# A change to a kernel

A Trainium2 kernel in Tile. Each change is traced through the code before it is run; then its result is given, and at the end why.

## The inputs

From the reference program:

~~~python
kernel_name = 'mk_cond_seq_d1_seqx_r2_4bd396'
~~~

The reference program's inputs, by name, type and shape:

~~~text
x: float32 [8, 1024, 512]
cond_1024: float32 [8, 512]
L0_cond_Wqkv: float32 [512, 1536]
L0_cond_Wproj: float32 [512, 512]
L0_cond_bproj: float32 [512]
L0_cond_W1: float32 [512, 2048]
L0_cond_b1: float32 [2048]
L0_cond_W2: float32 [2048, 512]
L0_cond_b2: float32 [512]
L0_cond_g1: float32 [512]
L0_cond_be1: float32 [512]
L0_cond_g2: float32 [512]
L0_cond_be2: float32 [512]
L0_cond_Wada: float32 [512, 3072]
L0_cond_bada: float32 [3072]
~~~

## The kernel

This version passes the check below. Parts that the changes do not touch are left out, as marked.

~~~python
from contextlib import ExitStack
import concourse.bass as bass
import concourse.tile as tile
from concourse import mybir
from concourse.bass import ts
from concourse.masks import make_causal_mask, make_identity
from concourse._compat import with_exitstack
F32 = mybir.dt.float32
BF16 = mybir.dt.bfloat16
AF = mybir.ActivationFunctionType
ALU = mybir.AluOpType
AX = mybir.AxisListType
# ... lines 13 to 36 left out
):
    nc = tc.nc
    B, T, D = x.shape
    HD = W1.shape[1]
    P = 128
    hd = D // H
    scale = float(hd) ** -0.5
    TB = 512
    NTT = TB // P
    NHALF = T // TB
    NC = D // P
# ... lines 48 to 50 left out
    NQ = HD // D
    HB = D // 2
    RING = 9
    const = ctx.enter_context(tc.tile_pool(name="const", bufs=1))
    wp = ctx.enter_context(tc.tile_pool(name="wp", bufs=RING))
    kvp = ctx.enter_context(tc.tile_pool(name="kvp", bufs=3))
    act = ctx.enter_context(tc.tile_pool(name="act", bufs=2))
    xrp = ctx.enter_context(tc.tile_pool(name="xrp", bufs=1))
    pp = ctx.enter_context(tc.tile_pool(name="pp", bufs=1))
    rowp = ctx.enter_context(tc.tile_pool(name="rowp", bufs=1))
    tmp = ctx.enter_context(tc.tile_pool(name="tmp", bufs=2))
    small = ctx.enter_context(tc.tile_pool(name="small", bufs=2))
    kept = ctx.enter_context(tc.tile_pool(name="kept", bufs=1, space=bass.MemoryType.DRAM))
    ps_st = ctx.enter_context(tc.tile_pool(name="ps_st", bufs=1, space=PSUM))
    ps_po = ctx.enter_context(tc.tile_pool(name="ps_po", bufs=1, space=PSUM))
    ps_l = ctx.enter_context(tc.tile_pool(name="ps_l", bufs=1, space=PSUM))
    ctx.enter_context(tc.manual_schedule())
    blocks = [(b, h) for b in range(B) for h in range(NHALF)]
    NB = len(blocks)
    now = {"PE": 0.0, "DVE": 0.0, "ACT": 0.0, "POOL": 0.0}
    written, left = {}, {}
    shape = [None]
    pool_spans = []
    NEVER = float("inf")
# ... lines 75 to 78 left out
    def due(reads=(), writes=()):
        t = 0.0
        for k in reads:
            t = max(t, written.get(k, 0.0))
        for k in writes:
            t = max(t, left.get(k, 0.0))
        return t
    def note(engine, ns, reads=(), writes=(), port=False):
        start = max(now[engine], due(reads, writes))
# ... lines 88 to 90 left out
        now[engine] = end
# ... lines 92 to 94 left out
        for k in reads:
            left[k] = max(left.get(k, 0.0), end + SYNC)
        for k in writes:
            written[k] = end + SYNC
        return end
    def note_pe(ns, form, reads=(), writes=()):
        now["PE"] = max(now["PE"], due(reads, writes))
        if shape[0] != form:
            shape[0] = form
            now["PE"] += SWITCH
        note("PE", ns, reads)
        spent[0] += ns
        for k in writes:
            written[k] = now["PE"] + PIPE
# ... lines 109 to 116 left out
    def sooner(reads, writes, dve, act):
        t = due(reads, writes)
        return "DVE" if max(now["DVE"], t) + dve <= max(now["ACT"], t) + act else "ACT"
    margin = [1500]
    def either(out, a, b, op, reads, writes):
# ... lines 122 to 126 left out
        if max(now["DVE"], t) + on_dve + margin[0] < max(now["POOL"], t) + on_pool:
# ... lines 128 to 135 left out
    def bank_at():
        free = [left.get(("l", i), 0.0) for i in range(3) if not live[i]]
        return min(free, default=NEVER)
    def lin_bank():
        i = min(
            (i for i in range(3) if not live[i]),
            key=lambda i: left.get(("l", i), 0.0),
# ... lines 143 to 145 left out
    def copy_out(dst, bank, src, writes=(), last=True):
        key = ("l", bank)
        if sooner([key], writes, 690, 585) == "DVE":
            nc.vector.tensor_copy(dst, src)
            note("DVE", 690, [key], writes)
        else:
            nc.scalar.copy(dst, src)
            note_act(585, None, [key], writes)
        live[bank] = not last
    def combine_out(out, bank, src, other, reads=(), writes=(), op=ALU.add, last=True):
        nc.vector.tensor_tensor(out, src, other, op)
        note("DVE", 690, [("l", bank), *reads], writes)
        live[bank] = not last
    def matmul(ps, lhsT, rhs, start, stop, reads=(), bank=None):
        for j in range(HPG):
            r = slice(j * hd, (j + 1) * hd)
            nc.tensor.matmul(
                ps[r, :], lhsT[:, r], rhs, start=start, stop=stop, skip_group_check=True
            )
        n = 1
        for d in rhs.shape[1:]:
            n *= d
        note_pe(2 * COLUMN * n, "columns", reads, [] if bank is None else [("l", bank)])
    MM = 853
    TR = 108
    def rows_of(w, i, k):
        r0 = (i * NC + k) * P
        return w[r0 : r0 + P, :]
    def quarter(w, i, kh, fh):
        r0, f0 = kh * HB, i * D + fh * HB
        if w is W2:
            r0, f0 = kh * (HD // 2) + i * HB, fh * HB
        return w[r0 : r0 + HB, f0 : f0 + HB].rearrange("(k p) n -> p k n", p=P)
    def mlp_steps(n):
        return [("u", n, i) for i in range(NQ)] + [("d", n, part) for part in range(4)]
    plan = {
        -1: [("mod", 1), ("turn",), ("mod", 0), ("sums", "k", 0), ("at", 0)]
        + [("load_xa", 1), ("sums", "q", 0), ("k", 0), ("norm_a", 1), ("q", 0), ("columns",)]
        + [("sums", "v", 0), ("at", 1), ("v", 0)],
# ... lines 185 to 217 stand in the diff
    def source_of(step):
        kind = step[0]
        if kind == "u":
            return W1, step[-1]
        if kind == "proj":
            return Wproj, 0
        return column_source[kind]
    ORDER = ("A11", "A12", "S2", "S1", "S3", "S4", "A22")
    DOWN_ORDER = (("A11", "S1"), ("S4", "A12"), ("S2",), ("S3", "A22"))
    AT = {"A11": (0, 0), "A12": (1, 0), "A22": (1, 1)}
    FULL = {"A11": (0, 0), "A12": (1, 0), "A21": (0, 1), "A22": (1, 1)}
    RAW = ((0, 0), (1, 0), (0, 1), (1, 1))
    GATES = {"a": (2, bproj), "m": (5, None)}
    def raw_step(step):
        return step[0] in ("k", "q", "v") and step[1] == 0
    def pieces_of(step):
        kind = step[0]
        if kind == "mod" and step[1] < 2:
            return []
        if kind == "mod":
            return [(Wada, step[1], kh, fh) for kh, fh in RAW]
        if kind == "gates":
            return [(Wada, GATES[step[1]][0], kh, fh) for kh, fh in RAW]
        if kind == "beside":
            return pieces_of(step[1])
        if kind == "proj" and step[1] not in plain_proj:
            return [(Wproj, 0, *AT[a]) if a in AT else (Wproj, 0, a) for a in ORDER]
        if kind == "proj":
            return [(Wproj, 0, k) for k in range(NC)]
        if kind == "d":
            return [
                (W2, i, *AT[a]) if a in AT else (W2, i, a)
                for a in DOWN_ORDER[step[2]]
                for i in range(NQ)
# ... lines 252 to 260 left out
    order = [at for w in range(-1, NB + 1) for step in plan[w] for at in pieces_of(step)]
    costs = {"at": 16 * TR, "mt": 16 * TR, "gates": 4 * MM, "mod": 4 * MM}
    costs["at"] = 0
    costs.update({kind: 14 * MM for kind in ("k", "q", "v", "u", "proj")})
    def planned_time(w):
        parts = sum(8 * MM * len(DOWN_ORDER[step[2]]) for step in plan[w] if step[0] == "d")
        return parts + sum(costs.get(step[0], 0) for step in plan[w])
    ring, used, taken = [], set(), [0]
    queue_free = [0.0]
    def fetch(upto=NEVER):
        while len(ring) < min(len(order), upto) and (len(ring) < RING or len(ring) - RING in used):
# ... lines 272 to 276 left out
            w = wp.tile([P, D], F32, tag="w", name=f"w_{i}")
            if len(at) == 4:
                nc.sync.dma_start(w.rearrange("p (k n) -> p k n", n=HB), quarter(*at))
            elif is_sum:
# ... lines 281 to 284 left out
            queue_free[0] = max(queue_free[0], now["PE"]) + 450
# ... lines 286 to 303 left out
    def row_tile(name):
        return tmp.tile([P, NTT, D], F32, tag="hat", name=name, bufs=1)
    def load_x(n):
        b, h = blocks[n]
# ... lines 308 to 321 left out
    for i in (1, 0):
        ada[i] = act.tile([P, NC, TB], F32, tag="hT", name=f"ada_{i}", bufs=NQ)
        for kh in range(2):
            nc.sync.dma_start(
                ada[i][:, 2 * kh : 2 * kh + 2, :],
                Wada[kh * HB : (kh + 1) * HB, i * D : (i + 1) * D].rearrange("(k p) n -> p k n", p=P),
            )
    cond_act = tmp.tile([P, TB], F32, tag="top", name="cond_act", bufs=1)[:B, :]
# ... lines 330 to 334 left out
    for some in row_sets:
        count = sum(n for _, n in some)
# ... lines 337 to 377 left out
    def modulation(i):
        at = [] if i in ada else take(4)
# ... lines 380 to 398 left out
        flat = small.tile([P, P], F32, tag="flat", name=f"flat_{i}", bufs=1)
# ... lines 400 to 407 left out
        if i in NORMS:
# ... lines 409 to 413 left out
            nc.vector.scalar_tensor_tensor(gain, grown, 1.0, spread(o_g), ALU.add, ALU.mult)
            nc.vector.scalar_tensor_tensor(shift, grown, 1.0, spread(o_b), ALU.add, ALU.mult)
            nc.vector.tensor_tensor(shift, shift, spread(O_BADA + shift_at * NC), ALU.add)
# ... lines 417 to 427 left out
    def gates(kind):
        i, bias = GATES[kind]
        at = take(4)
        part = {kf: halves(j) for kf, j in zip(RAW, at)}
        b_gate = tmp.tile([P, D], F32, tag="y", name=f"b_gate_{kind}")[:B, :]
        nc.sync.dma_start(b_gate, bada[i * D : (i + 1) * D].unsqueeze(0).to_broadcast([B, D]))
        if bias is not None:
            b_out = tmp.tile([P, D], F32, tag="y", name=f"b_out_{kind}")[:B, :]
            nc.sync.dma_start(b_out, bias.unsqueeze(0).to_broadcast([B, D]))
# ... lines 437 to 455 left out
        for name, row in made:
            kept_rows[name] = kept.tile([B, D], F32, tag=f"kept_{name}", name=f"kept_{name}")
            nc.sync.dma_start(kept_rows[name], row)
    def gate_broadcasts(b, kind):
        for name in [name for name in (f"g{kind}", f"gb{kind}") if name in kept_rows]:
            row = rowp.tile([P, D], F32, tag=f"row{name}", name=f"row_{name}_{b}")
            nc.sync.dma_start(row, kept_rows[name][b : b + 1, :].to_broadcast([P, D]))
# ... lines 463 to 465 left out
        at = sum(1 for other in jobs if other[2]) if first else len(jobs)
        jobs.insert(at, (job, reads, first))
    def run_jobs(everything=False):
        while jobs and (
            everything or (now["DVE"] <= now["PE"] and due(jobs[0][1]) <= now["PE"])
# ... lines 471 to 473 left out
    def run_transfers(everything=False):
        while transfers and (
            everything or max(queue_free[0], transfers[0][0]) <= now["PE"]
        ):
            ready, transfer = transfers.pop(0)
            queue_free[0] = max(queue_free[0], now["PE"], ready) + 700
            transfer()
    pool_jobs = []
    def run_pool_jobs(everything=False):
        while pool_jobs and (
            everything or (now["POOL"] <= now["PE"] and due(pool_jobs[0][1]) <= now["PE"])
# ... lines 485 to 493 left out
    def run_excursions(limit=None):
        n = len(excursions) if limit is None else min(limit, len(excursions))
        for _ in range(n):
            excursions.pop(0)[0]()
    def hurry():
        while jobs and due(jobs[0][1]) <= now["PE"] + 500:
            jobs.pop(0)[0]()
        while excursions and due(excursions[0][1]) <= now["PE"] + 500:
            excursions.pop(0)[0]()
    hats, last_rows = {}, []
    def normalize(tiles, key, sources):
        for t in range(NTT):
            written["hat", key, t] = NEVER
# ... lines 507 to 510 left out
        def statistics(t):
            st = small.tile([P, nc.vector.BN_STATS_DIM], F32, tag="st", name=f"st_{key}_{t}")
# ... lines 513 to 525 left out
        def apply():
            rows = row_tile(f"xh_{key}") if key[0] == "m" else None
            for t, xt in enumerate(tiles):
                xh = xt if rows is None else rows[:, t, :]
                if key == "a0" and t % 2:
                    nc.vector.tensor_scalar(
                        xh, xt, rstd[:, t : t + 1], offset[:, t : t + 1], ALU.mult, ALU.add
# ... lines 533 to 543 left out
    def normalize_tile(xt, key, t, source):
        mv = small.tile([P, 2], F32, tag="mv1", name=f"mv_{key}_{t}")
        rstd = small.tile([P, 1], F32, tag="rstd1", name=f"rstd_{key}_{t}")
        offset = small.tile([P, 1], F32, tag="offset1", name=f"offset_{key}_{t}")
        st = small.tile([P, nc.vector.BN_STATS_DIM], F32, tag="st", name=f"st_{key}_{t}")
# ... lines 549 to 555 left out
        written["hat", key, t] = NEVER
# ... lines 557 to 575 left out
    def turn_rows(key, tiles, xm):
        squares = xm.rearrange("p c (j r) -> p (c j) r", r=P)
        there = kept.tile([D, TB], F32, tag=f"turned_{int(key[1:]) % 2}", name=f"turned_{key}")
        def turn(t):
# ... lines 580 to 583 left out
            if t == NTT - 1:
                ready = now["DVE"] + SYNC
                for a in range(P // SQ):
                    transfers.append((ready, lambda a=a: put(a)))
                transfers.append((ready + 5000, get))
# ... lines 589 to 593 left out
        def get():
            nc.sync.dma_start(xm, there.rearrange("(c p) n -> p c n", p=P))
            written["spread", key] = queue_free[0] + 5000
        written["spread", key] = NEVER
        for t in range(NTT):
            add_job(lambda t=t: turn(t), [("hat", key, t)])
    def modulated(key, gain, shift, b, guards):
        for t in ("B11", "B21", "B22", "T1", "T2", "T3", "T4"):
            written[key, t] = NEVER
# ... lines 603 to 619 left out
        at = {t: (key, t) for t in part}
# ... lines 621 to 624 left out
        for c in range(NC):
# ... lines 626 to 629 left out
            elif turned is None:
# ... lines 631 to 641 left out
            writes = [at["B11"], at["T1"]] if c < 2 else [at["B21"], at["B22"]]
            cost = 500 if rows_turned else 770
            on_dve = sooner([held], writes, cost, 780) == "DVE" if turned is None else c % 2
            if on_dve:
                nc.vector.tensor_scalar(
                    xm[:, c, :], from_ps, gain[:, c, b : b + 1], shift[:, c, b : b + 1],
                    ALU.mult, ALU.add,
                )
                note("DVE", cost, [held], writes, port=rows_turned)
            else:
                nc.scalar.activation(
                    xm[:, c, :], from_ps, AF.Identity,
                    bias=shift[:, c, b : b + 1], scale=gain[:, c, b : b + 1],
                )
                note_act(780, None, [held], writes)
            if turned is None and not rows_turned:
                live[bank] = False
            if c == 1:
                nc.vector.tensor_tensor(part["T1"], part["T1"], part["B11"], ALU.subtract)
                note("DVE", 700, [at["B11"], at["T1"]], [at["T1"]], port=True)
        nc.vector.tensor_tensor(part["T2"], part["B22"], part["T1"], ALU.subtract)
        note("DVE", 700, [at["B22"], at["T1"]], [at["T2"]], port=True)
        for out, a, b in (("T3", "T2", "B11"), ("T4", "B21", "T2")):
            if turned is None:
                either(part[out], part[a], part[b], ALU.subtract, [at[a], at[b]], [at[out]])
            else:
                nc.vector.tensor_tensor(part[out], part[a], part[b], ALU.subtract)
                note("DVE", 700, [at[a], at[b]], [at[out]], port=True)
    def accumulate(pairs, reads=(), close=True):
        yield reads, [BANK]
        bank = lin_bank()
        for i, (lhsT, rhs) in enumerate(pairs):
            if i:
                yield [], []
# ... lines 676 to 682 stand in the diff
    LABEL = {id(Wqkv): "qkv", id(W1): "up", id(W2): "down", id(Wproj): "proj"}
    def keep(w, i, a, piece):
        at = kept.tile([P, D], F32, tag=f"kept_{LABEL[id(w)]}_{i}_{a}", name=f"kept_{LABEL[id(w)]}_{i}_{a}")
        kept_sums[id(w), i, a] = at
        nc.sync.dma_start(at, piece)
    def weight_sums(step, part):
        w, i = source_of(step)
        stage = act.tile([P, NC, TB], F32, tag="hT", name=f"sums_{step[0]}_{i}", bufs=NQ)
        got = {"A11": part[0, 0], "A12": part[1, 0], "A21": part[0, 1], "A22": part[1, 1]}
        for j, (out, a, b, op) in enumerate(SUMS):
            got[out] = stage[:, j, :].rearrange("p (k n) -> p k n", n=HB)
            nc.gpsimd.tensor_tensor(got[out], got[a], got[b], op)
            keys = [("sums", *step, x) for x in (a, b)]
            note("POOL", 1290, keys, [("sums", *step, out)])
            keep(w, i, out, stage[:, j, :])
        return got
    IN_PLACE = (("A22", "A21", "A22", ALU.add, "S1"), ("A21", "A11", "A21", ALU.subtract, "S3"),
                ("A11", "A22", "A11", ALU.subtract, "S2"), ("A12", "A12", "A11", ALU.subtract, "S4"))
    def preparation():
        todo = [(Wproj, 0)] + [(w, i) for w in (W1, W2) for i in range(NQ)]
        loaded = []
        def load(w, i):
            stage = act.tile([P, NC, TB], F32, tag="hT", name=f"prep_{LABEL[id(w)]}_{i}", bufs=NQ)
            got = {}
            for j, kf in enumerate(RAW):
                a = next(a for a in ("A11", "A12", "A21", "A22") if FULL[a] == kf)
                got[a] = stage[:, j, :]
                nc.sync.dma_start(got[a].rearrange("p (k n) -> p k n", n=HB), quarter(w, i, *kf))
            loaded.append((w, i, got, now["PE"] + 12000))
        load(*todo.pop(0))
        while loaded:
            if todo:
                load(*todo.pop(0))
            w, i, got, ready = loaded.pop(0)
            if (w is W2, i) == (True, 0):
                written["prepared up"] = 0.0
# ... lines 719 to 724 left out
    def run_preparation(everything=False):
        while prepared[0] is not None:
            if not everything and (
                now["PE"] < prepared[0][1] or min(now["POOL"], now["DVE"]) > now["PE"]
# ... lines 729 to 732 left out
            except StopIteration:
                prepared[0] = None
                written["prepared"] = 0.0
    summed = {}
    def sum_weights(step):
        at = take(4)
# ... lines 739 to 743 left out
    def strassen(step, x, dest, target, row, done, put=None, after={}):
        name = "_".join(map(str, step))
# ... lines 746 to 753 left out
        def product(a, t, bank=None):
            start = bank is None
            reads = [(x, t)] + ([("sums", *step, a)] if raw and a[0] == "S" else [])
            for i in range(2):
                for k in range(2):
                    if i + k:
                        yield [], []
                    elif start:
# ... lines 762 to 780 left out
        def place(f, t, bank, other=None, reads=(), last=True):
            if put is not None:
                put(f, t, bank, blocks_of(bank), other, reads, last)
            elif other is None:
# ... lines 785 to 787 left out
        def partial(kind):
            return tmp.tile([P, 2, HB], F32, tag=kind, name=f"{kind}_{name}", bufs=1)
        k1, k2, k4 = "p1", "u2", "u4"
        a = yield from product("A11", "B11")
        p1 = partial("p1")
        copy_out(p1, a, blocks_of(a), [k1], last=False)
        before = tail_key[0]
        early = written.get(before, 0.0) == NEVER
        if early:
            a = yield from product("A12", "B21", a)
            place(0, 0, a)
        b = yield from product("S2", "T2")
        if written.get(before, 0.0) == NEVER:
            yield [before], []
        u2 = partial("u2")
        combine_out(u2, b, blocks_of(b), p1, [k1], [k2])
        if not early:
            a = yield from product("A12", "B21", a)
            place(0, 0, a)
        c = yield from product("S1", "T1")
        u4 = partial("u4")
        combine_out(u4, c, blocks_of(c), u2, [k2], [k4], last=False)
        d = yield from product("S3", "T3")
        place(1, 1, d, u4, [k4], last=False)
        key = ("tail", *step)
        def tail():
            yield from product("S4", "B22", c)
            place(0, 1, c, u2, [k2])
            yield from product("A22", "T4", d)
            place(1, 0, d, u2, [k2])
            if raw:
                release(*at)
            written[key] = 0.0
            done()
# ... lines 822 to 830 stand in the diff
            f"a{n}",
            lambda f, t: dst[:, half(f, 2), half(t, HB)],
            (tag, n),
            False,
            done,
        )
    def project_v(step):
        n = step[1]
        yield [("free for v", n)], []
        def valued_now():
            valued.add(n)
            written["v done", n] = 0.0
        v = kvp.tile([P, NTT, D], F32, tag="v", name=f"v_{n}", bufs=2)
        vs[n] = v
        yield from strassen(
            step,
            f"a{n}",
            lambda f, t: v[:, half(t, 2), half(f, HB)],
            ("v", n),
            True,
            valued_now,
        )
    residual, stored = {}, {}
    y_count, y_keys = [0], {}
    def y_key(kind, new=False):
        if kind not in y_keys or new:
            y_keys[kind] = ("y", y_count[0] % 2)
            y_count[0] += 1
        return y_keys[kind]
    LANDING = 10000
    def add_to(xt, other, reads, writes, op=ALU.add):
        either(xt, xt, other, op, [*reads, *writes], writes)
    def half_sums(n, t):
        att = qTs[n]
# ... lines 865 to 867 left out
        if t == "T1":
# ... lines 869 to 873 left out
            for other in ("B11", "B21", "B22"):
                written[key, other] = 0.0
            for other in ("T2", "T3", "T4"):
                written[key, other] = NEVER
        part = xm_of[key]
        if t == "T2":
            part[t] = tmp.tile([P, 2, HB], F32, tag="t2", name=f"t2_{n}", bufs=1)
# ... lines 881 to 884 left out
    def project_half(n):
        yield [("attended", n)], []
        half_sums(n, "T2")
        for other in ("B11", "B21", "B22"):
            written[f"p{n}", other] = written["att", n]
        for t in range(NTT):
            xt_job = lambda t=t: add_to(
                residual[n][:, t, :], gate_rows["gba"], [("row", "gba")], [("xr", n, t)]
            )
            pool_jobs.append((xt_job, [("xr", n, t)]))
        def put(f, t, bank, ps, other, reads, last):
            c = half(f, HB)
            y = tmp.tile([P, 2, HB], F32, tag="y", name=f"y_{n}_{f}_{t}", bufs=2)
            ky = y_key("proj", True)
# ... lines 899 to 904 left out
            add_to(residual[n][:, half(t, 2), c], y, [ky], [("xr", n, 2 * t), ("xr", n, 2 * t + 1)])
        def done():
            run_pool_jobs(True)
            normalize([residual[n][:, t, :] for t in range(NTT)], f"m{n}", [("xr", n, t) for t in range(NTT)])
            written["normal", n] = 0.0
        after = {"B11": lambda: half_sums(n, "T3"), "B21": lambda: half_sums(n, "T4")}
        yield from strassen(("proj", n), f"p{n}", None, None, True, done, put, after)
    def project_out(n):
        at = take(NC)
# ... lines 914 to 916 left out
        for t, xt in enumerate(tiles):
            xt_job = lambda t=t, xt=xt: add_to(xt, gate_rows["gba"], [("row", "gba")], [("xr", n, t)])
            pool_jobs.append((xt_job, [("xr", n, t)]))
        last = n == NB - 1
        begun = []
        def begin(t):
            bank = yield from accumulate(
# ... lines 924 to 926 left out
        for t, xt in enumerate(tiles):
            if last:
                while len(begun) <= max(t, 1):
                    yield from begin(len(begun))
# ... lines 931 to 936 left out
            else:
                bank = yield from accumulate(
                    [(attT[:, c, ts(t, P)], piece(at[c])) for c in range(NC)], [("att", n)]
                )
            y = tmp.tile([P, D], F32, tag="y", name=f"y_{n}_{t}", bufs=2)
            ky = y_key("proj", True)
            combine_out(y, bank, banks[bank], gate_rows["ga"], [("row", "ga")], [ky], ALU.mult)
            if last:
                run_pool_jobs(True)
                nc.vector.tensor_tensor(xt, xt, y, ALU.add)
                note("DVE", 700, [ky, ("xr", n, t)], [("xr", n, t)], port=True)
                following = normalize_tile(xt, f"m{n}", t, ("xr", n, t))
# ... lines 949 to 951 left out
            else:
                add_to(xt, y, [ky], [("xr", n, t)])
# ... lines 954 to 957 left out
        if not last:
            normalize(tiles, f"m{n}", [("xr", n, t) for t in range(NTT)])
    def up(step):
        _, n, q = step
# ... lines 962 to 969 left out
        def finished():
            if q == NQ - 1:
                written["m used", n] = 0.0
# ... lines 973 to 975 left out
        written["g", n, q] = NEVER
        hT = act.tile([P, NC, TB], F32, tag="hT", name=f"hT_{n}_{q}", bufs=NQ)
        hTs[n, q] = hT
        yield from strassen(
# ... lines 980 to 987 left out
    def settle(n, f, t, y, ky):
        c = half(f, HB)
        gate = gate_rows["gm"][:, c].unsqueeze(1).to_broadcast([P, 2, HB])
        keys = [("xr", n, 2 * t), ("xr", n, 2 * t + 1)]
        add_to(y, gate, [("row", "gm")], [ky], ALU.mult)
        add_to(residual[n][:, half(t, 2), c], y, [ky], keys)
    def store(n, t):
        b, h = blocks[n]
# ... lines 996 to 998 left out
        stored[n + 1] = max(stored.get(n + 1, 0.0), due([("xr", n, 2 * t), ("xr", n, 2 * t + 1)]))
    def down(n, part):
        left_half, right_half = slice(0, HB), slice(HB, TB)
        at = iter(take(NQ * len(DOWN_ORDER[part])))
# ... lines 1003 to 1035 left out
        def last_product(u3, next_pieces):
# ... lines 1037 to 1039 left out
            xr = residual[n]
            b, h = blocks[n]
            for m in range(2):
                nc.vector.tensor_tensor(u3[:, m, :], u3[:, m, :], gate, ALU.mult)
                nc.vector.tensor_tensor(xr[:, m, c], xr[:, m, c], u3[:, m, :], ALU.add)
                note("DVE", 800, [key("u3")], [("xr", n, m)])
            for m in range(2):
# ... lines 1047 to 1060 left out
                nc.vector.tensor_tensor(xr[:, m, c], xr[:, m, c], y, ALU.add)
                note("DVE", 800, [("l", bank)], [("xr", n, m)])
                live[bank] = False
                r0 = h * TB + m * P
                nc.sync.dma_start(out[b, r0 : r0 + P, :], xr[:, m, :])
            release(*next_pieces)
        def stage(kind, tag, bufs=1):
            return tmp.tile([P, 2, HB], F32, tag=tag, name=f"{kind}_d_{n}", bufs=bufs)
        def key(kind):
            return {"u1": "p1", "u3": "p1", "u5": "u4", "u2": "u2"}.get(kind) or y_key(kind)
        got = partials
        if part == 0:
            yield [("g", n, 0), ("g", n, 1), "prepared"], []
            combine(nc.vector, "B12", "B12", "B11")
            bank, ps = yield from product("B11")
# ... lines 1076 to 1078 left out
            bank, ps = yield from product("B12")
            got["u5"] = stage("p5", "u4")
            copy_out(got["u5"], bank, ps, [key("u5")])
        elif part == 1:
            bank, ps = yield from product("B22")
# ... lines 1084 to 1088 left out
            bank, ps = yield from product("B21")
# ... lines 1090 to 1094 left out
        elif part == 2:
            bank, ps = yield from product("B22")
# ... lines 1097 to 1100 left out
            settle(n, 0, 1, v3, key("v3"))
            add_to(u2, b2_rows[:, 1:, :].to_broadcast([P, 2, HB]), [], [key("u2")])
        else:
            u2, u5 = got["u2"], got["u5"]
            bank, ps = yield from product("B11")
            u3 = stage("u3", "p1")
            combine_out(u3, bank, ps, u2, [key("u2")], [key("u3")])
            add_to(u5, u3, [key("u3")], [key("u5")])
            settle(n, 1, 1, u5, key("u5"))
            store(n, 1)
            if n == NB - 1:
                yield from last_product(u3, next_pieces=[next(at) for _ in range(NQ)])
                return
            bank, ps = yield from product("B21")
            y = stage("y21", "y", 2)
            y_key("y21", True)
            combine_out(y, bank, ps, u3, [key("u3")], [key("y21")])
            settle(n, 1, 0, y, key("y21"))
            store(n, 0)
            for q in range(NQ):
                hTs.pop((n, q))
    def perform(step):
        kind = step[0]
        if kind == "mod":
            yield from modulation(step[1])
        elif kind == "columns":
            parameter_columns()
        elif kind == "turn":
            yield from turn_first()
        elif kind == "gates":
            yield from gates(step[1])
        elif kind == "load_xa":
            x_pre[step[1]] = load_x(step[1])
            written["x", f"a{step[1]}"] = now["PE"] + 6000
# ... lines 1135 to 1149 stand in the diff
            normalize(x_pre.pop(step[1]), key, [("x", key)] * NTT)
        elif kind == "at":
            n = step[1]
            guards = [("m used", n - 3)] if n > 2 else [("v done", 0)] if n == 2 else []
            start(modulated(f"a{n}", *columns_of["a"], blocks[n][0], guards))
        elif kind == "beside":
            start(perform(step[1]))
        elif kind == "sums":
            sum_weights(step[1:])
        elif kind == "mt":
            n = step[1]
            guards = [("v done", n + 1)]
# ... lines 1162 to 1168 stand in the diff
            yield from project_v(step)
        elif kind == "preps":
            prepared[0] = [preparation(), 0.0]
            written["prepared up"] = written["prepared"] = NEVER
        elif kind == "rows":
            gate_broadcasts(*step[1:])
        elif kind == "proj":
            n = step[1]
            written["hat", f"m{n}", 0] = NEVER
            yield from (project_out if n in plain_proj else project_half)(n)
        elif kind == "u":
            yield from up(step)
        elif kind == "d":
            yield from down(*step[1:])
    def linear(windows):
        for w in windows:
            for step in plan[w]:
                yield from perform(step)
    main, sides = [None, None], []
    stream = {"due": 0.0, "rate": 0.0}
    def advance(thread):
        try:
            thread[1] = next(thread[0])
        except StopIteration:
            thread[0] = None
            if thread is not main:
                sides.remove(thread)
    def start(it):
        thread = [it, None]
        sides.append(thread)
        advance(thread)
    def wait_of(need):
        reads, writes = need
        t = due(reads, [k for k in writes if k is not BANK])
        if BANK in writes:
            t = max(t, bank_at())
        return max(0.0, t - now["PE"])
    def threads():
        return sides + ([main] if main[0] is not None else [])
    def linear_wait():
        return min((wait_of(thread[1]) for thread in threads()), default=NEVER)
    def work():
        if linear_wait() == NEVER:
# ... lines 1212 to 1214 left out
        if linear_wait() == NEVER:
            run_preparation(True)
        assert linear_wait() < NEVER
        before = spent[0]
# ... lines 1219 to 1233 left out
    def until(condition):
        while not condition():
            work()
    def step_aside(reads, writes):
        while threads():
            if linear_wait() == NEVER:
                hurry()
            own, other = wait_of((reads, writes)), linear_wait()
            if done_linear[0] < stream["due"]:
                if other > own + 100:
                    break
            elif own <= max(other, 50):
                break
            work()
        while BANK in writes and bank_at() == NEVER:
# ... lines 1249 to 1254 left out
    groups = [(n, g) for n in range(NB) for g in range(NC)]
    def score_units(n, g):
        h = blocks[n][1]
# ... lines 1258 to 1270 left out
    def weight_units(n, g):
        h = blocks[n][1]
# ... lines 1273 to 1284 left out
    units = [u for ng in groups for u in score_units(*ng)]
# ... lines 1286 to 1289 left out
    unit_at = [0]
# ... lines 1291 to 1293 left out
    def keys_of(n, kh):
        return kTs[n - blocks[n][1] + kh]
# ... lines 1296 to 1300 left out
    def scores(n, g, parts):
        h = blocks[n][1]
        for gg in {part[4]: None for part in parts}:
            if (n, gg) not in maxima:
                maxima[n, gg] = small.tile([P, 2, NTT, HPG], F32, tag="mx", name=f"mx_{n}_{gg}")
        reads = [("qT", n), ("kT", n - h + parts[0][1])]
# ... lines 1307 to 1314 left out
        if units[unit_at[0] + 1 :] == [] or units[unit_at[0] + 1][:2] != (n, g):
            split_maxima(n, g, h)
    def scores_by_heads(n, g, parts, reads):
        h = blocks[n][1]
        for some in (range(HPG - 1), range(HPG - 1, HPG)):
# ... lines 1320 to 1333 left out
            for j, bank in of.items():
                if parts[0][1] == h:
# ... lines 1336 to 1340 left out
                    nc.vector.tensor_tensor(place, place, shape_of, ALU.add)
# ... lines 1342 to 1348 left out
    def scores_at_once(n, g, parts, reads):
        h = blocks[n][1]
        step_aside(reads, ["st"])
        sc = ps_st.tile([P, HPG, TB], F32, tag="st", name=f"sc_{n}_{g}_{parts[0][0]}_{parts[0][1]}")
# ... lines 1353 to 1364 left out
        if parts[0][1] == h:
# ... lines 1366 to 1369 left out
            nc.vector.tensor_tensor(place, place, shape_of.to_broadcast(place.shape), ALU.add)
# ... lines 1371 to 1376 left out
    def split_maxima(n, g, h):
# ... lines 1378 to 1381 left out
        rest = small.tile([P, NTT, HPG], F32, tag="rest", name=f"rest_{n}_{g}")
# ... lines 1383 to 1386 left out
        on_pool = max(now["POOL"], ready) + 1000 < max(now["DVE"], ready) + 2200
# ... lines 1388 to 1392 left out
        for _ in range(4):
# ... lines 1394 to 1398 left out
    def maxima_rows():
        while rows_due:
# ... lines 1401 to 1411 left out
            row = tmp.tile([P, TB], BF16, tag="mrow", name=f"mrow_{n}_{g}")
# ... lines 1413 to 1419 left out
    def weights_T(n, g, parts):
        h = blocks[n][1]
        qT = qTs[n]
        reads = [("qT", n), ("kT", n)] + [("mrow", n, gg) for gg in {part[3] for part in parts}]
        step_aside(reads, ["st"])
        st = ps_st.tile([P, HPG, TB], F32, tag="st", name=f"st_{n}_{g}_{parts[0][0]}")
# ... lines 1426 to 1437 left out
        for k, c0, w, gg in parts:
            kT = keys_of(n, k // NTT)
            for j in range(HPG):
                r = slice(j * hd, (j + 1) * hd)
                nc.tensor.matmul(
                    st[:, j, c0 : c0 + w],
                    kT[r, gg, ts(k % NTT, P)],
# ... lines 1445 to 1451 left out
        pT = pp.tile([P, HPG, TB], F32, tag=f"p{slot}", name=f"pT_{n}_{g}_{parts[0][0]}")
# ... lines 1453 to 1456 left out
        if parts[0][0] >= h * NTT:
            for _, c0, _, _ in parts:
# ... lines 1459 to 1470 left out
    def weigh(n, g, parts, pT, slot, last):
        h = blocks[n][1]
        reads = [("p", slot), ("v", n - h + parts[-1][0] // NTT)]
        step_aside(reads, ["po"] if parts[0][0] == 0 else [])
        if parts[0][0] == 0:
            outs[n, g] = ps_po.tile([P, TB], F32, tag="o", name=f"po_{n}_{g}")
        po = outs[n, g]
        for k, c0, w, _ in parts:
# ... lines 1479 to 1490 left out
    def finish(n, g):
# ... lines 1492 to 1494 left out
        step_aside([("acc", n, g), *(("p", slot) for *_, slot in more)], [BANK])
        bank = lin_bank()
        terms = [(0, TB, acc, slot)] + [(c0, w, pT, slot) for parts, pT, slot in more for _, c0, w, _ in parts]
# ... lines 1498 to 1505 left out
        free_p.extend([slot, *(held for *_, held in more)])
        top = tmp.tile([P, TB], F32, tag="top", name=f"top_{n}_{g}", bufs=1)
        rec = tmp.tile([P, TB], F32, tag="rec", name=f"rec_{n}_{g}", bufs=1)
# ... lines 1509 to 1526 left out
        if (n, g) == first_end:
# ... lines 1528 to 1530 left out
            written["attended", n] = 0.0
# ... lines 1532 to 1535 left out
        if n == NB - 1 and g == NC - 2:
# ... lines 1537 to 1540 left out
        if g == NC - 1:
            written["attended", n] = 0.0
    shared = {}
    def add_weights(n, g, parts, pT, slot):
        if (n, g) == first_end:
            unadded.append((parts, pT, slot))
            return
        acc, first = totals[n, g]
        for _, c0, w, _ in parts:
            for j in range(HPG):
                into = acc[:, j, TB - w :]
                keys = [("p", slot)], [("acc", n, g), ("p", first)]
                if j % 2 and (n, g) == groups[-1]:
                    nc.vector.tensor_tensor(into, into, pT[:, j, c0 : c0 + w], ALU.add)
                    note("DVE", 150 + 2 * w, *keys, port=True)
                else:
                    nc.gpsimd.tensor_tensor(into, into, pT[:, j, c0 : c0 + w], ALU.add)
                    note("POOL", 230 + 2.07 * w, *keys)
    def attend():
        previous = None
        for n in range(NB):
            h = blocks[n][1]
            slots = []
            mine = sum(exp_need(parts) for g in range(NC) for parts in weight_units(n, g))
            for g in range(NC):
                nxt = groups.index((n, g)) + 1
                n_slots = len(weight_units(n, g))
                over = n_slots - 1 if g % 2 == 0 else n_slots
                for k in range(n_slots):
                    upto = len(units)
                    if nxt < len(groups):
                        lo, m = first_unit[groups[nxt]], len(score_units(*groups[nxt]))
                        upto = lo + min(m, -(-(k + 2) * m // over))
                        if (n, g) == (0, NC - 1) and k < n_slots - 1:
                            upto = lo + k
                        if k == n_slots - 1 and nxt + 1 < len(groups):
                            upto += max(1, len(score_units(*groups[nxt + 1])) // n_slots)
                    slots.append((g, k, n_slots, upto))
            mine += sum(score_need(*unit) for unit in units[unit_at[0] : slots[-1][3]])
# ... lines 1580 to 1585 stand in the diff
                parts = weight_units(n, g)[k]
                while rows_due and any((n, part[3]) not in m_rows for part in parts):
                    maxima_rows()
                pT, slot = weights_T(n, g, parts)
                run_excursions(1)
                pace(exp_need(parts))
                maxima_rows()
                if previous is not None:
                    close(*previous)
                for i in (n, n + 1) if h == 0 else (n,):
                    written["free for v", i] = 0.0
                if k > 0:
                    add_weights(n, g, [part for part in parts if part[3] == g], pT, slot)
                previous = (n, g, parts, pT, slot, k == n_slots - 1)
                if (n, g, k) == (0, NC - 1, n_slots - 1):
                    next_scores()
                    close(*previous)
                    previous = None
                while unit_at[0] < upto:
                    ns = score_need(*units[unit_at[0]])
                    next_scores()
                    if h == 0:
                        run_excursions(1)
                    pace(ns)
                if previous is None:
                    maxima_rows()
        return previous
    def close(n, g, parts, pT, slot, last):
        until(lambda: n - blocks[n][1] + parts[-1][0] // NTT in valued)
        own, other = [[part for part in parts if (part[3] == g) == of] for of in (True, False)]
        weigh(n, g, own, pT, slot, last)
        if other:
            shared[n, g + 1] = other, pT, slot
        elif parts[0][0] > 0 and (n, g) != first_end:
            free_p.append(slot)
        if parts[0][0] == 0:
            totals[n, g] = (pT, slot)
            if (n, g) in shared:
                more, pT, slot = shared.pop((n, g))
                weigh(n, g, more, pT, slot, False)
                add_weights(n, g, more, pT, slot)
                if (n, g) != first_end:
                    free_p.append(slot)
# ... lines 1629 to 1635 stand in the diff
        stream["due"] += ns * stream["rate"]
    def exp_need(parts):
        used = parts[-1][1] + parts[-1][2]
        return 600 + 900 * used / TB
    def score_need(n, g, parts):
        ns = 300 + sum(100 + 2100 * w / TB for _, _, _, w, _ in parts)
        return ns + (150 + 550 * len(parts) if parts[0][1] == blocks[n][1] else 0)
# ... lines 1643 to 1648 stand in the diff
        if n > 1:
            written["free for v", n] = NEVER
        if n > 2:
            written["free for k", n] = NEVER
    for t in range(NTT):
        written["att", NB - 1, t] = NEVER
    ident_b = const.tile([P, P], BF16, tag="ident_b", name="ident_b")
    nc.vector.tensor_copy(ident_b, ident)
    normalize(x_pre.pop(0), "a0", [("x", "a0")] * NTT)
    run_jobs(True)
    open_main([-1], 1.0)
    b2_rows = const.tile([P, 2, HB], F32, tag="b2_rows", name="b2_rows")
    nc.scalar.dma_start(b2_rows.rearrange("p a n -> p (a n)"), b2.unsqueeze(0).to_broadcast([P, D]))
    nc.gpsimd.tensor_tensor(b2_rows[:, 1, :], b2_rows[:, 1, :], b2_rows[:, 0, :], ALU.subtract)
    until(lambda: 0 in projected)
    for _ in range(len(TRIANGLE)):
        next_scores()
    maxima_rows()
    next_scores()
    until(lambda: main[0] is None)
    alone[0] = False
    open_main(range(NB + 1), 1.0)
    open_unit = attend()
    alone[0] = True
    margin[0] = 0
    run_excursions()
    run_jobs(True)
    written["attended", NB - 1] = 0.0
    close(*open_unit)
    run_jobs(True)
    drain()
_INS = [
    "x",
    "cond_1024",
# ... lines 1683 to 1697 left out
def kernel(**inputs):
# ... lines 1699 to 1701 left out
    from concourse import mybir as _mybir
    from concourse.bass_utils import run_bass_kernel_spmd as _run
# ... lines 1704 to 1721 left out
~~~

## The check

Each version is built for the chip and then run in the instruction-level simulator with its race detector on. The run must end, and the outputs must be finite and agree with the reference within bounds. A version can fail by a data race, a semaphore race, a deadlock, NaN or inf, wrong values, a read of memory that it has not written, or a refusal by the build. The simulator fills memory that was never written with NaN and refuses most reads of bytes that still belong to an earlier tile. Tile gives a tile its slot at its first write; tiles of one tag take their slots in the order in which the code first writes them, while other ready work may be reordered; a deadlock over slots is found when the kernel is built.

## Change 1, to the kernel above

~~~diff
--- before.py
+++ after.py
@@ -185,33 +185,36 @@
         0: [("load_xa", 2), ("preps",), ("k", 1), ("norm_a", 2), ("gates", "a"), ("q", 1)]
         + [("mod", 4), ("at", 2), ("v", 1), ("mod", 3), ("gates", "m")],
     }
-    late = []
+    late, downs = [], []
     for w in range(1, NB):
         n = w - 1
         m = mlp_steps(n)
         even = blocks[n][1] == 0
         rows_a = [("rows", blocks[n][0], "a")] if even else []
         rows_m = [("rows", blocks[n][0], "m")] if even else []
-        own = m[:1] + ([("load_xa", w + 2)] if w + 2 < NB else []) + m[1:3]
-        own += [("norm_a", w + 2)] if w + 2 < NB else []
+        at = [("at", w + 2)] if w + 2 < NB else []
+        ups = m[:1] + ([("load_xa", w + 2)] if w + 2 < NB else []) + m[1:3]
+        ups += ([("norm_a", w + 2)] if w + 2 < NB else []) + m[3:4] + at
+        head = rows_a + [("load_xr", n)]
+        if w == 1:
+            steps = head + [("k", w + 1), ("proj", n), ("mt", n), ("q", w + 1)]
+        elif w == 2:
+            steps = downs[2:] + [("v", w)] + head + [("proj", n), ("mt", n), ("q", w + 1), ("k", w + 1)]
+        elif w < NB - 1:
+            steps = late + head + [("v", w), ("proj", n), ("mt", n)] + downs + [("q", w + 1), ("k", w + 1)]
+        else:
+            steps = late + head + [("v", w), ("proj", n), ("mt", n)] + downs
+        cut = m[2] if blocks[w][1] == 0 else None
+        i = ups.index(cut) if cut in ups else len(ups)
+        plan[w] = steps + rows_m + ups[:i]
+        late, downs = ups[i:], m[4:]
+        if w == 1:
+            plan[w] += downs[:2]
         if w == NB - 1:
-            steps = late[:1] + [("load_xr", n)] + rows_a + [("proj", n), ("mt", n)] + late[1:]
-            steps += [("v", w)] + rows_m + own + m[3:6]
-            late = m[6:]
-        else:
-            steps = late + [("v", w), ("load_xr", n)] + rows_a + [("proj", n), ("k", w + 1)]
-            if w == 1:
-                steps = [("load_xr", n)] + rows_a + [("k", w + 1), ("proj", n)]
-            steps += [("mt", n), ("q", w + 1)] + rows_m + own
-            at = [("at", w + 2)] if w + 2 < NB else []
-            if blocks[w][1] == 0:
-                late = m[3:4] + at + m[4:]
-            else:
-                steps += m[3:4] + at + m[4:6]
-                late = m[6:]
-        plan[w] = steps
+            plan[w] += late + downs[:2]
+            downs = downs[2:]
     n = NB - 1
-    plan[NB] = [("load_xr", n), late[0], ("beside", ("proj", n)), late[1], ("mt", n)] + mlp_steps(n)
+    plan[NB] = [("load_xr", n), downs[0], ("beside", ("proj", n)), downs[1], ("mt", n)] + mlp_steps(n)
     plain_proj = (NB - 2, NB - 1)
     kept_sums = {}
     column_source = {"k": (Wqkv, 1), "q": (Wqkv, 0), "v": (Wqkv, 2)}
@@ -676,7 +679,7 @@
             matmul(banks[bank], lhsT, rhs, i == 0, close and i == len(pairs) - 1, reads, bank)
         return bank
     qTs, kTs, vs = {}, {}, {}
-    projected, valued = set(), set()
+    projected, keyed, valued = set(), set(), set()
     xm_of, hTs, hidden = {}, {}, set()
     SUMS = (("S1", "A21", "A22", ALU.add), ("S2", "S1", "A11", ALU.subtract),
             ("S3", "A11", "A21", ALU.subtract), ("S4", "A12", "S2", ALU.subtract))
@@ -822,9 +825,14 @@
         written[key] = NEVER
         tail_key[0] = key
         start(tail())
+    def key_tag(n):
+        return "odd_kT" if n % 2 else f"even_kT_{n // 2 % 2}"
     def project_T(step, store, pool, tag, done):
         n = step[1]
-        dst = pool.tile([P, NC, TB], F32, tag=tag, name=f"{tag}_{n}")
+        if tag == "kT":
+            dst = pool.tile([P, NC, TB], F32, tag=key_tag(n), name=f"{tag}_{n}", bufs=1)
+        else:
+            dst = pool.tile([P, NC, TB], F32, tag=tag, name=f"{tag}_{n}")
         store[n] = dst
         yield from strassen(
             step,
@@ -1135,15 +1143,17 @@
         elif kind == "load_xr":
             n = step[1]
             b, h = blocks[n]
-            if n == NB - 2:
-                xr = kvp.tile([P, NTT, D], F32, tag="kT", name=f"xr_{n}")
+            if n % 2:
+                yield [("free for xr", n)], []
+                spare = key_tag(min(n + 3, NB))
+                xr = kvp.tile([P, NTT, D], F32, tag=spare, name=f"xr_{n}", bufs=1)
             else:
                 xr = xrp.tile([P, NTT, D], F32, tag="xr", name=f"xr_{n}")
             residual[n] = xr
             for t in range(NTT):
                 r0 = h * TB + t * P
                 nc.sync.dma_start(xr[:, t, :], x[b, r0 : r0 + P, :])
-                landed = max(now["PE"], stored.get(n, 0.0)) + LANDING + 700 * t
+                landed = max(now["PE"], stored.get(n - 1, 0.0)) + LANDING + 700 * t
                 written["xr", n, t] = landed
         elif kind == "norm_a":
             key = f"a{step[1]}"
@@ -1162,7 +1172,7 @@
             start(modulated(f"m{n}", *columns_of["m"], blocks[n][0], guards))
         elif kind == "k":
             yield [("free for k", step[1])], []
-            yield from project_T(step, kTs, kvp, "kT", lambda: None)
+            yield from project_T(step, kTs, kvp, "kT", lambda: keyed.add(step[1]))
         elif kind == "q":
             yield from project_T(step, qTs, act, "qT", lambda: projected.add(step[1]))
         elif kind == "v":
@@ -1580,6 +1590,7 @@
             stream["rate"] = planned_time(n) / mine * (0.7 if n == 0 else 1.0)
             written["free for k", n + 2 if n % 2 else n + 1] = 0.0
             written["free for k", n + 1] = 0.0
+            written["free for xr", n - 1] = 0.0
             for g, k, n_slots, upto in slots:
                 if (n, g) == groups[-1]:
                     margin[0] = -2000
@@ -1629,7 +1640,7 @@
         if last:
             finish(n, g)
     def next_scores():
-        until(lambda: units[unit_at[0]][0] in projected)
+        until(lambda: units[unit_at[0]][0] in projected & keyed)
         scores(*units[unit_at[0]])
         unit_at[0] += 1
     def pace(ns):
@@ -1643,6 +1654,7 @@
     needs = sum(exp_need(parts) for n in range(NB) for g in range(NC) for parts in weight_units(n, g))
     needs += sum(score_need(*unit) for unit in units)
     for n in range(NB):
+        written["free for xr", n] = 0.0 if n == NB - 1 else NEVER
         written["attended", n] = NEVER
         written["v done", n] = NEVER
         written["m used", n] = NEVER
~~~

### Trace

1. Hunks in order.
- Plan: `ups`, `late` and `downs` are regrouped, so the down steps of block n follow `("proj", n+1)`, and q comes before k.
- A new set `keyed`.
- `key_tag`: kT tiles move from tag "kT" (3 slots) to `odd_kT`, `even_kT_0`, `even_kT_1`, each `bufs=1`, in `kvp`.
- `load_xr`: odd n waits on "free for xr" and takes `key_tag(min(n + 3, NB))`; even n keeps `xrp` "xr"; `landed` uses `stored[n - 1]`.
- The "k" step adds to `keyed`.
- `attend` sets "free for xr" n-1.
- `next_scores` waits on `projected & keyed`.
- Initial "free for xr" values.

2. Shapes. `up` lists show `m[1:3]`, `m[3:4]`, `m[4:]`, so NQ=4. `halves` of NC and `[P, NC, TB]` staging give NC=4, D=512. `maxima` `[P, 2, ...]` and `n % 2` give NHALF=2. NB is even; NB=8 is used below. Space: tag "kT" of kvp had 3 slots of 8 KiB per partition; three tags of one 8 KiB slot give 24 KiB again. `xr` `[P, NTT, D]` is also 8 KiB.

3. The plan by hand. `cut` is u2 for even w, None for odd w.
- w=1: rows a, xr0, k2, proj0, mt0, q2, rows m, u0,0, load_xa3, u0,1, u0,2, norm_a3, u0,3, at3, d0,0, d0,1. late=[].
- w=2: d0,2, d0,3, v2, xr1, proj1, mt1, q3, k3, u1,0, load_xa4, u1,1. late=[u1,2, norm_a4, u1,3, at4].
- w=3: late, rows a(b1), xr2, v3, proj2, mt2, d1,0..3, q4, k4, rows m(b1), u2,0..3 with at5.
- w=4: xr3, v4, proj3, mt3, d2,0..3, q5, k5, u3,0, load_xa6, u3,1.
- w=7: late(u5,2, u5,3), rows a, xr6, v7, proj6, mt6, d5, rows m, u6,0..3, d6,0, d6,1.
- w=8: xr7, d6,2, beside proj7, d6,3, mt7, mlp 7.
Every u, d, k, q, v, at, norm_a and load_xa appears once. `order` and `take` both follow the plan.

4. Do gate rows change under a pending reader? "gm" is read in `settle`; rows m(b1) is written after d1,3 in w=3, and rows m(b3) after d5 in w=7. "ga" of batch 0 is last read by proj1 in w=2, before rows a(b1), provided its tail has run; u1,0 follows through `mt`, which needs the finished projection. Closed.

5. Slot sequences of the key tags.
- `even_kT_0`: k0, xr1 (key_tag(4)), k4, xr5 (key_tag(8)).
- `even_kT_1`: k2, xr3 (key_tag(6)), k6.
- `odd_kT`: k1, k3, k5, k7.
- xr7: min(10, 8)=8, `even_kT_0`, after xr5.
xr1 is loaded after "free for xr" 1, set when `attend` begins block 2. k0 is read by blocks 0 and 1 through `keys_of` in `scores` and `weights_T`; all of block 1's `weights_T` are traced by then, and the pending `close` reads v only. xr1's last reader is `store` in d1,3, before k4 in w=3. xr3 dies in d3,3 (w=5) before k6. xr5 dies in w=7 before xr7. With NB=4, xr3 takes key_tag(4) after xr1, whose d steps come in w=3. No reader is traced after its successor's write.

6. `odd_kT` has one slot. k3 waits on "free for k" 3; the initial loop sets it NEVER for n>2. `attend(1)` sets n+2=3 and n+1=2. So k3 is flagged free as block 1's attention begins, while k1 is read through all of block 1. With 3 slots k3 replaced k0, so that was right before. Now k3 replaces k1. Can k3 be traced before block 1's last `weights_T`? If so, its evacuation waits for later-traced PE reads, possibly a cycle over the slot.

7. Following step 6. `open_main(range(NB + 1), 1.0)` runs all windows as one stream, so only `yield`s guard it. In w=2, xr1 precedes k3 and waits on "free for xr" 1, NEVER until `attend(2)`. proj1 also waits on "attended" 1. Hence k3 is traced after block 1's attention. In w=4, xr3 waits for `attend(4)` and precedes k5, which covers k3's readers in block 3. In w=6, xr5 covers k7 against k5. The suspicion closes on `yield [("free for xr", n)], []`.

8. Even keys. k4 waits on flag 4, set by `attend(2)` through n+1=3? No: even n sets only n+1. `attend(3)` sets 5 and 4. k4 is in w=3 after proj2, so it waits for `attend(3)`, which starts without needing k4. Block 4 scores are traced ahead in the last group of block 3 via `until(... projected & keyed)`; main can reach k4 then. k6's predecessor xr3 is settled in step 5.

9. Trace-time stall: can attention wait on a main step that waits on attention? Block 3's first scores are taken during the last group of block 2 and need q3, k3 from w=2. These need xr1 (freed at `attend(2)`), proj1 ("attended" 1, set in `finish` during block 2's first slot), v2 ("free for v" 2, set in the same first slot). `close` of block 1's last unit needs only v≤1. Block 2's `close` needs v2, reachable before xr1. Block 4's scores, taken late in block 3, need w=3 up to k4: v3 is freed in block 2 (h=0 frees n, n+1), proj2 needs "attended" 2. Block 5's, late in block 4: xr3, v4, proj3, d2, q5, k5, all free by the end of block 4's first slot. In w=4 xr3 precedes v4; both flags are set by then. No cycle.

10. qT slots (act, 2). q3 replaces q1, which holds the attention output read by proj1; proj1 and mt1 precede q3. `start(modulated m1)` is a side thread, and proj1's `tail` may still be untraced when q3 begins. `strassen` yields on `before` ahead of `u2`, but `place(0, 0, a)` in the `early` branch writes q3 first. The old plan had proj n, k, mt, q, so a full k product forced the tail out first. Now q directly follows proj. The tail's `product("S4", "B22")` and `product("A22", "T4")` read `xm_of["p1"]`, where B22 is built from `att = qTs[n]`. Does q3's first write precede those reads?

11. In w=2: proj1 ends with `written[key] = NEVER; start(tail())`, which advances to the first yield only. mt1 starts. q3 allocates `qT_3`; after A11·B11, `early` is true if the tail has not reached `written[key] = 0.0`, and `place(0, 0, a)` writes qT_3 while tail matmuls on qT_1 may be untraced. The selection in `work()` is left out. `threads()` lists sides first, and the tail's waits are `(x, t)` keys; T4 is produced after B21 and may be late. The tail has 8 matmul yields against main's 8 before the write. If qT_3's copy is traced first, it waits on the tail's later PE reads; those need banks c and d, already held, and PE order places them after q3's matmuls, which use the third bank. The tail's `put` ops are not readers of qT_1. The PE reads need T4, traced earlier. Whether B22 lies in `att` is left out; even so the copy is released when the PE reads finish, so no cycle forms unless PE work that waits for the copy is traced ahead of them. For w≥3 four d steps lie between.

12. `a` operand lifetimes: `at` guards "m used" n-3. at4 follows u1,3, at5 follows u2,3. mt n guards "v done" n+1: v precedes mt in w=2 to w=7; v1 is in plan 0. In w=3 at4 is alive, m2 is written by mt2 and stays through q4, k4 until u2; the old odd window held the same set (at late, v, proj, mt, q, u). The slot count is left out. In w=4, a5 and m3 coexist with a4 freed by v4.

13. hT (4 slots): u2,0 follows d1,3; u3,0 follows d2,3. The `hat` tile of m n (`bufs=1`) is consumed by the side thread. `stored.get(n - 1)` only feeds timing: xr2 follows d0,3 stores, xr4 follows d2.

14. No certain fault was found. The riskiest access is k(odd) in the single `odd_kT` slot, closed by the "free for xr" yield. Second is q3 directly behind proj1's tail, with shared "u2"/"u4"/"y" tags and lines left out, where a slot deadlock is possible. The forecast is a pass.

Verdict before the run: it passes the check (chance of passing: 62 in 100).

### Result

The version passed the check. It also gave the right result on a Trainium2 chip.

## Why change 1 passed

A near version read memory that it had not written, or went out of bounds:

~~~text
RuntimeError: Attempt to read data for sbuf tensor kT_4_8140 (id: 639) accessed memory that's potentially conflicting with
  - xr_1_4862 (line 1149, id: 394)
~~~

From that version to this one:

~~~diff
--- before.py
+++ after.py
@@ -680,5 +680,5 @@
         return bank
     qTs, kTs, vs = {}, {}, {}
-    projected, valued = set(), set()
+    projected, keyed, valued = set(), set(), set()
     xm_of, hTs, hidden = {}, {}, set()
     SUMS = (("S1", "A21", "A22", ALU.add), ("S2", "S1", "A11", ALU.subtract),
@@ -1173,5 +1173,5 @@
         elif kind == "k":
             yield [("free for k", step[1])], []
-            yield from project_T(step, kTs, kvp, "kT", lambda: None)
+            yield from project_T(step, kTs, kvp, "kT", lambda: keyed.add(step[1]))
         elif kind == "q":
             yield from project_T(step, qTs, act, "qT", lambda: projected.add(step[1]))
@@ -1641,5 +1641,5 @@
             finish(n, g)
     def next_scores():
-        until(lambda: units[unit_at[0]][0] in projected)
+        until(lambda: units[unit_at[0]][0] in projected & keyed)
         scores(*units[unit_at[0]])
         unit_at[0] += 1
~~~

The change reorders the plan to `("q", w + 1), ("k", w + 1)` for w≥2. In the earlier kernel k came before q, and `strassen` waits on the previous tail (`before = tail_key[0]`, `yield [before], []`). So `in projected` also meant that kT was fully written. With q first, that no longer follows.

The rule comes from the code and the check: a read must be traced after its own tile's first writes of the bytes that it reads. `until(lambda: units[unit_at[0]][0] in projected & keyed)` restores it, with `keyed.add(step[1])` called as `done()` at the end of k's `tail()`.

The near version waits on `projected` alone. q4's tail runs as a side thread while the main stream enters k4, where `store[n] = dst` publishes `kT_4` before it is filled. When q4 finishes, block 4's scores can be traced. Block 4 has h=0, so its keys are `kT_4` itself.

`key_tag(4)` is `even_kT_0`, and `xr_1` took `key_tag(min(n + 3, NB))`, the same single slot. The unwritten parts of `kT_4` still held `xr_1`, which is the pair the message names. The reader is likely a score matmul; the message does not name it.

The trace in hindsight. No single step decided it. Steps 5, 7 and 9 closed the slot order and stalls, but the guard that the near version lacks is named only in steps 1 and 8 and implied in step 9, never as protecting `kT_4` reads; step 14 ranks other accesses first.

Step 6 is false: "k3 replaced k0, so that was right before". Block 1 still reads k0 when `attend(1)` frees flag 3. The protection was `("proj", n)` ahead of k, waiting on "attended" 1.

Step 1 is too broad: by step 3's own list, d0,0 to d0,3 all precede proj1, d6,0 to d6,2 precede proj7, and w=1 keeps k2 before q2.

Step 10 is too broad as well: at w=1 the old plan already had k2, proj0, mt0, q2, so a q directly behind proj and mt was not new.

Steps 8 and 9 place the next block's first scores in the last group, but `upto += max(1, ...)` already takes at least one in the last slot of the group before; the stall argument does not depend on it.

NB=8 was a guess; x `[8, 1024, 512]` gives B=8, so NB=16. Steps 7, 11 and 12 rested on left-out lines. The pass settles the doubts over q3 behind proj1's tail and over the slot count.

To carry over. When a change swaps the order of two producer steps, check every trace-time wait that named only the formerly later producer: it no longer implies that the other tile's writes were traced. In a shared one-slot tag, an early read meets the previous tile's bytes.
